# A change to a kernel

A Trainium2 kernel in Tile. Each change is traced through the code before it is run; then its result is given, and at the end why.

## The inputs

From the reference program:

~~~python
kernel_name = 'mk_gnn_ffn_d1_gnn_r8_61dbb5'
~~~

The reference program's inputs, by name, type and shape:

~~~text
x: float32 [1250, 512]
src: int32 [41250]
dst: int32 [41250]
L0_gnn_W1: float32 [128, 512]
L0_gnn_b1: float32 [128]
L0_gnn_W2: float32 [64, 128]
L0_gnn_b2: float32 [64]
L0_gnn_Wd1: float32 [128, 64]
L0_gnn_bd1: float32 [128]
L0_gnn_Wd2: float32 [256, 128]
L0_gnn_bd2: float32 [256]
L0_gnn_Wd3: float32 [512, 256]
L0_gnn_bd3: float32 [512]
L0_ffn_expert_weights: float32 [512, 2]
L0_ffn_expert_indices: int32 [512, 2]
L0_ffn_w1: float32 [8, 512, 256]
L0_ffn_w2: float32 [8, 256, 512]
~~~

## The kernel

This version passes the check below. Parts that the changes do not touch are left out, as marked.

~~~python
from contextlib import ExitStack
import concourse.bass as bass
import concourse.tile as tile
from concourse import mybir
from concourse.masks import make_identity
from concourse._compat import with_exitstack
F32 = mybir.dt.float32
F16 = mybir.dt.float16
BF16 = mybir.dt.bfloat16
U16 = mybir.dt.uint16
I32 = mybir.dt.int32
AF = mybir.ActivationFunctionType
OP = mybir.AluOpType
P = 128
LN_EPS = 1e-5
def kernel_body(tc, *args):
    nc = tc.nc
    with tc.tile_pool(name="flag", bufs=1) as pool:
        flag = pool.tile([1, 1], I32, name="flag")
        earlier = sorted_path(tc, flag, *args)
        missed = nc.values_load(flag[0:1, 0:1], min_val=0, max_val=1)
        with tc.If(missed == 1):
            general_path(tc, earlier, *args)
GN = 6
SL = 256
WIN = 896
GB = 8
SG = 16
LATE = 2
TW = 16
CAP = 160
SHARED = ((0, 1, 2, 3), (4, 5, 6, 7))
LAYER = (4, 6, 8, 10, 12)
# ... lines 34 to 56 left out
):
    nc = tc.nc
    N, D = x.shape
    E = src.shape[0]
    HID = W1T.shape[1]
    LAT = W2T.shape[1]
    D1 = Wd1T.shape[1]
    D2 = Wd2T.shape[1]
    NT = (N + P - 1) // P
    KD = D // P
    K2 = D2 // P
    TOK, TOPK = ew.shape
    TT = TOK // P
    NE, _, FF = w1.shape
    KF = FF // P
    assert HID == P and D1 == P and D == 512 and TOK == 512 and 2 * LAT == P
    NG = (N + GN - 1) // GN
    LASTG = (NG - 1) // SG * SG
    CG = (NG + 1) // 2
    NK = GN * NT
    HT = SL // P
    assert HT == 2 and CG <= P and NT <= TW and GB * NK <= 512
    assert LATE * NT % 4 == 0 and NK % 4 == 0
    def rows(t):
        return min(P, N - t * P)
    NF = N // P
    chunks = [(c, min(512, N - c)) for c in range(0, N, 512)]
    WAHEAD = 3
    MORE = 2
    REST = CAP - P
    ST = NE + len(SHARED)
# ... lines 88 to 91 left out
    const = ctx.enter_context(tc.tile_pool(name="const", bufs=1))
    big = ctx.enter_context(tc.tile_pool(name="big", bufs=1))
    wring = ctx.enter_context(tc.tile_pool(name="wring", bufs=WAHEAD))
    work = ctx.enter_context(tc.tile_pool(name="work", bufs=2))
    dram = ctx.enter_context(tc.tile_pool(name="dram", bufs=1, space=bass.MemoryType.DRAM))
    held = ctx.enter_context(tc.tile_pool(name="held", bufs=len(chunks), space=bass.MemoryType.PSUM))
    graph_only = ctx.enter_context(ExitStack())
    graph = graph_only.enter_context(tc.tile_pool(name="graph", bufs=1))
    ohp = graph_only.enter_context(tc.tile_pool(name="ohp", bufs=3))
    accs = graph_only.enter_context(tc.tile_pool(name="accs", bufs=2, space=bass.MemoryType.PSUM))
    mixed = graph_only.enter_context(tc.tile_pool(name="mixed", bufs=3, space=bass.MemoryType.PSUM))
    def held_bank(name):
        return held.tile([P, 512], F32, tag="held", name=name)
    def bank(name):
        return mixed.tile([P, 512], F32, tag="mixed", name=name)
# ... lines 107 to 109 left out
    win = graph.tile([CG, 2, WIN], I32)
    rest = []
    for c in range(2):
        starts = [min(max(slope * (c * CG + p) - half, 0), last) for p in range(CG)]
        inner = [p for p in range(CG) if 0 < starts[p] < last]
        lo, hi = inner[0], inner[0] + len(inner) // 16 * 16
        cuts = sorted({0, lo, hi, inner[-1] + 1, CG})
        for a, b in zip(cuts[:-1], cuts[1:]):
            step = starts[a + 1] - starts[a] if b - a > 1 else 0
            assert all(starts[p] == starts[a] + step * (p - a) for p in range(a, b))
# ... lines 120 to 125 left out
            else:
                rest.append(piece)
    for to, of in rest:
        nc.scalar.dma_start(out=to, in_=of)
    xs = big.tile([P, NT, D], F32)
    W1s = graph.tile([P, KD, HID], F32)
    SOON = 5
    def load_x(t, q):
        return q.dma_start(out=xs[: rows(t), t, :], in_=x[t * P : t * P + rows(t)]).ins
    for t in range(SOON):
        load_x(t, nc.sync)
        if t == 0:
            nc.sync.dma_start(out=W1s, in_=W1T.rearrange("(k p) f -> p k f", p=P))
    ews = const.tile([P, TT, TOPK], F32)
    eis = const.tile([P, TT, TOPK], I32)
    nc.sync.dma_start(out=eis, in_=ei.rearrange("(t p) k -> p t k", p=P))
    nc.sync.dma_start(out=ews, in_=ew.rearrange("(t p) k -> p t k", p=P))
    gi = const.tile([CG, 2], F32)
# ... lines 144 to 146 left out
    iota_m = const.tile([P, P], F16)
# ... lines 148 to 150 left out
    iota_n = const.tile([P, GN, NT], F16)
# ... lines 152 to 159 left out
    ident = const.tile([P, P], F32)
    make_identity(nc, ident)
    node0 = const.tile([CG, 2], F32)
    nc.vector.tensor_scalar(node0, gi, float(GN), None, op0=OP.mult)
    first = const.tile([CG, 2], F32)
    nc.vector.tensor_scalar(first, gi, float(slope), float(half), op0=OP.mult, op1=OP.subtract)
    nc.vector.tensor_scalar(first, first, 0.0, float(last), op0=OP.max, op1=OP.min)
    lead = const.tile([CG, 2, 2], F32)
    nc.vector.tensor_scalar(lead[:, 0, :], gi, -float(GN), None, op0=OP.mult)
    nc.vector.tensor_scalar(lead[:, 1, :], gi, -float(GN * TW), None, op0=OP.mult)
    ones16 = const.tile([P, 1], F16)
    nc.vector.memset(ones16, 1.0)
    ones = const.tile([P, 1], F32)
    nc.vector.memset(ones, 1.0)
    eps = const.tile([P, 1], F32)
    nc.vector.memset(eps, LN_EPS)
    warm = const.tile([P, 1], F32)
    nc.scalar.activation(warm, eps, AF.Sqrt)
    ident16 = const.tile([P, P], F16)
    nc.vector.tensor_copy(ident16, ident)
    identb = const.tile([P, P], BF16)
    nc.vector.tensor_copy(identb, ident)
    mv = const.tile([P, NT, 2], F32)
    squares = const.tile([P, NT], F32)
    nmean = const.tile([P, NT], F32)
    portion = graph.tile([P, P], F32)
    nc.vector.memset(portion, 1.0 / D)
    W1c = graph.tile([P, KD, HID + 1], F32)
    nc.vector.memset(W1c[:, :, HID:], 1.0 / D)
    deg = const.tile([P, NT], F32)
    roots = const.tile([P, 2, NT], F32)
    root, dcol = roots[:, 0], roots[:, 1]
    hs = graph.tile([P, NT, HID], F32)
    h2 = graph.tile([P, NT, LAT], F32)
    if NF < NT:
# ... lines 195 to 198 left out
        nc.vector.memset(deg[edge:, NF:], 0.0)
        nc.vector.memset(hs[edge:, NF, :], 0.0)
        nc.vector.memset(h2[edge:, NF, :], 0.0)
    lates = [graph.tile([P, SG, NK], F16, name=f"on1_{i}") for i in range(3)]
    for late in lates:
        nc.gpsimd.memset(late, 0.0)
    zero = graph.tile([P, D], F32)
    nc.gpsimd.memset(zero, 0.0)
    iota_d = graph.tile([P, 2, HT * CG, GN], F16)
    less = const.tile([CG, 2], F32)
    begin = const.tile([CG, 2], I32)
    sg = graph.tile([CG, 2, SL], I32)
    dg = graph.tile([CG, 2, SL], I32)
    gathers = []
    winh = win.bitcast(U16).rearrange("p c (w two) -> p c w two", two=2)
    for c in range(2):
        junk = graph.tile([CG, WIN], F16, tag="junk", name=f"junk{c}")
# ... lines 216 to 232 left out
        for a, to in ((dst, dg), (src, sg)):
            gathers.append(
                nc.gpsimd.indirect_dma_start(
                    out=to[:, c, :],
# ... lines 237 to 247 left out
    for t in range(SOON, NT):
        ins = load_x(t, nc.sync)
        if t == SOON:
            tc.add_manual_dep(
# ... lines 252 to 256 left out
    PER = 3
    groups = [(a, min(NT, a + PER)) for a in range(0, NT, PER)]
    HM = HID + 1
    assert NT == 3 * PER + 1 and PER * HM <= 512
    products = [held_bank(f"ph{j}") for j in range(3)]
    product_last = graph.tile([P, HM], F32)
    def center_weights():
        cm = bank("cm")[:, :HID]
        for k in range(KD):
            nc.tensor.matmul(cm, portion, W1s[:, k, :], start=(k == 0), stop=(k == KD - 1))
        nc.vector.tensor_sub(W1c[:, :, :HID], W1s, cm.unsqueeze(1).broadcast_to([P, KD, HID]))
    def statistics(t):
        r = rows(t)
        st = work.tile([P, 6], F32, tag="st", name=f"st{t}")
        nc.vector.bn_stats(st[:r], xs[:r, t, :])
        nc.vector.bn_aggr(mv[:r, t, :], st[:r])
    def made_product(t):
        if t == NT - 1:
            return product_last
        return products[t // PER][:, t % PER * HM : (t % PER + 1) * HM]
    def mean(t):
        r = rows(t)
        nc.scalar.mul(nmean[:r, t : t + 1], made_product(t)[:r, HID:], -1.0)
    def square(t):
        r = rows(t)
        junk = graph.tile([P, D], BF16, tag="square", name=f"square{t}")
        nc.scalar.activation(
            junk[:r],
            xs[:r, t, :],
            AF.Square,
            bias=nmean[:r, t : t + 1],
            accum_out=squares[:r, t : t + 1],
        )
    xTs = {}
    def turned(t):
        r = rows(t)
        pt = bank(f"pt{t}").rearrange("p (k r) -> p k r", k=KD)
        for k in range(KD):
            nc.tensor.transpose(pt[:, k, :r], xs[:r, t, k * P : (k + 1) * P], ident[:r, :r])
        xTs[t] = work.tile([P, KD, P], F32, tag="xT", name=f"xT{t}")
        nc.scalar.copy(xTs[t][:, :, :r], pt[:, :, :r])
    def product(t):
        r = rows(t)
        xT = xTs.pop(t)
        to = bank("ph_last")[:, :HM] if t == NT - 1 else made_product(t)
        for k in range(KD):
            nc.tensor.matmul(to[:r], xT[:, k, :r], W1c[:, k, :], start=(k == 0), stop=(k == KD - 1))
        if t == NT - 1:
            nc.scalar.copy(product_last[:r], to[:r])
    keys_m = graph.tile([P, 2 * CG, HT, 4], F16)
    keys_n = graph.tile([P, 2 * CG, HT, 4], F16)
    keys_d = graph.tile([P, 2, HT * CG, 2], F16)
    def keys(c):
        def new(dt, name):
            return graph.tile([CG, SL], dt, tag=name, name=f"{name}{c}")
        key_d = new(F16, "key_d")
        nc.scalar.activation(key_d, dg[:, c, :], AF.Identity, bias=lead[:, 0, c : c + 1])
        scaled = new(F32, "scaled")
        nc.scalar.activation(
            scaled, dg[:, c, :], AF.Identity, bias=lead[:, 1, c : c + 1], scale=float(TW)
        )
        return key_d, scaled
    def more_keys(c, key_d, scaled):
        def new(dt, name):
            return graph.tile([CG, SL], dt, tag=name, name=f"{name}{c}")
        hi7 = new(I32, "hi7")
        nc.vector.tensor_single_scalar(hi7, sg[:, c, :], 7, op=OP.logical_shift_right)
        key_m = new(F16, "key_m")
        nc.vector.scalar_tensor_tensor(
            key_m, hi7, float(-P), sg[:, c, :], op0=OP.mult, op1=OP.add
        )
        key_n = new(F16, "key_n")
        nc.vector.tensor_tensor(key_n, scaled, hi7, op=OP.add)
        return key_m, key_n, key_d
    def turn_keys(c, key_m, key_n, key_d):
        soon = 0 if c else SG
        def spread_out(to, pk, a, b, copy):
            view = pk[:, : HT * CG].rearrange("p (h g) -> p g h", h=HT)[:, a:b]
            copy(
                to[:, c * CG + a : c * CG + b],
                view.unsqueeze(3).broadcast_to([P, b - a, HT, 4]),
            )
        pks = []
        for key, name in ((key_m, "m"), (key_n, "n"), (key_d, "d")):
            pk = bank(f"pk{name}{c}")
            for h in range(HT):
                nc.tensor.matmul(
                    pk[:, h * CG : (h + 1) * CG],
                    key[:, h * P : (h + 1) * P],
                    ident16[:CG, :CG],
                    start=True,
                    stop=True,
                )
            pks.append(pk)
        if soon:
            spread_out(keys_m, pks[0], 0, soon, nc.scalar.copy)
            spread_out(keys_n, pks[1], 0, soon, nc.vector.tensor_copy)
        spread_out(keys_m, pks[0], soon, CG, nc.scalar.copy)
        spread_out(keys_n, pks[1], soon, CG, nc.scalar.copy)
        nc.scalar.copy(
            keys_d[:, c], pks[2][:, : HT * CG].unsqueeze(2).broadcast_to([P, HT * CG, 2])
        )
    lines = dram.tile([2, NT * P], F32, name="lines")
    drow = big.tile([P, N], F32)
    rrow = win.rearrange("p c w -> p (c w)").bitcast(F32)[0:1, :N]
    ohd = graph.tile([P, HT, 2 * CG, GN], F16)
    def degree_rows(c):
        nc.vector.tensor_tensor(
            ohd[:, :, c * CG : (c + 1) * CG].rearrange("p h g (a f) -> p h g a f", f=2),
            iota_d[:, c].rearrange("p (h g) (a f) -> p h g a f", h=HT, f=2),
            keys_d[:, c]
            .rearrange("p (h g) f -> p h g f", h=HT)
            .unsqueeze(3)
            .broadcast_to([P, HT, CG, GN // 2, 2]),
            op=OP.is_equal,
        )
    nodes = ohd.rearrange("p h g i -> p h (g i)")
    def degree_sums():
# ... lines 375 to 387 left out
        for r, ts in ((P, slice(0, NF)), (rows(NT - 1), slice(NF, NT))):
            nc.scalar.copy(deg[:r, ts], pd[:r, ts])
    def degree_inverse():
        nc.vector.reciprocal(dcol, root)
        nc.vector.tensor_mul(dcol2, dcol, dcol)
    def degree_lines():
        pt = bank("lines")
        nc.tensor.transpose(pt[: 2 * NT, :P], roots.rearrange("p a t -> p (a t)"), ident)
        turned_roots = h1T[: 2 * NT, :P]
        nc.scalar.copy(turned_roots, pt[: 2 * NT, :P])
        nc.sync.dma_start(out=lines.rearrange("a (t p) -> (a t) p", p=P), in_=turned_roots)
        nc.sync.dma_start(out=rrow, in_=lines[0:1, :N])
        nc.sync.dma_start(
            out=drow,
            in_=bass.AP(tensor=lines.tensor, offset=lines.offset + NT * P, ap=[[0, P], [1, N]]),
        )
    cuts = []
    slot = [0]
    def cut(h, parts, name, later=0):
        r, n = h.shape[0], h.free_size()
        low = work.tile([P, 512], F32, tag="low32", name=f"low{name}")[:r, :n]
        low = low.rearrange("p (a b) -> p a b", b=h.shape[2])
        nc.scalar.copy(parts[0], h)
        def middle():
            nc.vector.tensor_sub(low, h, parts[0])
            nc.scalar.copy(parts[1], low)
            cuts.append((slot[0], lambda: nc.vector.tensor_sub(parts[2], low, parts[1])))
        cuts.append((slot[0] + later, middle))
    def cut_on():
        ready = [c for c in cuts if c[0] < slot[0]][:2]
        for c in ready:
            cuts.remove(c)
            c[1]()
        slot[0] += 1
    hp = [graph.tile([P, NT, HID], BF16, name=f"hp{i}") for i in range(3)]
    scale = const.tile([P, NT], F32)
    dcol2 = const.tile([P, NT], F32)
    sd = const.tile([P, NT], F32)
    def deviations(a, b):
        if a == 0:
            nc.scalar.activation(sd[:, a:b], mv[:, a:b, 1], AF.Sqrt, bias=eps)
        else:
            nc.scalar.activation(sd[:, a:b], squares[:, a:b], AF.Sqrt, bias=eps, scale=1.0 / D)
    def scales(a, b):
        nc.vector.reciprocal(scale[:, a:b], sd[:, a:b])
        nc.vector.tensor_mul(scale[:, a:b], scale[:, a:b], dcol[:, a:b])
    def scaled_parts(j):
        ts = range(j * PER, min(NT, (j + 1) * PER))
        for t in ts:
            r = rows(t)
            nc.scalar.mul(
                hs[:r, t, :],
                made_product(t)[:r, :HID],
                scale[:r, t : t + 1],
            )
        s = slice(ts[0], ts[-1] + 1)
        cut(hs[:, s, :], [q[:, s, :] for q in hp], f"h{j}")
    T = big.tile([P, NT, NG * GN], BF16)
    supers = [(g, min(SG, NG - g)) for g in range(0, NG, SG)]
    def onehot(to, iota, key):
        n = iota.shape[1]
        j = key.shape[1]
        nc.vector.tensor_tensor(
            to.rearrange("p j (a f) -> p j a f", f=4),
            iota.rearrange("p (a f) -> p a f", f=4).unsqueeze(1).broadcast_to([P, j, n // 4, 4]),
            key.unsqueeze(2).broadcast_to([P, j, n // 4, 4]),
            op=OP.is_equal,
        )
    def source_rows(g0, ng):
        om = ohp.tile([P, SG * HT, P], F16, tag="om", name=f"om{g0}")
        km = keys_m.rearrange("p g h f -> p (g h) f")
        onehot(om[:, : ng * HT], iota_m, km[:, g0 * HT : (g0 + ng) * HT])
        return om
    def target_rows(g0, ng):
        on0 = ohp.tile([P, SG, NK], F16, tag="on0", name=f"on0_{g0}")
        onehot(on0[:, :ng], iota_n, keys_n[:, g0 : g0 + ng, 0, :])
        on1 = lates[g0 // SG % len(lates)]
        n0 = LATE * NT if g0 < LASTG else 0
        onehot(on1[:, :ng, n0:], iota_n[:, n0:], keys_n[:, g0 : g0 + ng, 1, :])
        return on0, on1
    counted = []
    def count(g0, ng, oh, at):
        om, on0, on1 = oh
        acc = accs.tile([P, 512], F32, tag="acc", name=f"acc{g0}")
        for g in range(ng):
# ... lines 473 to 482 left out
            )
        counted.append(
            nc.scalar.copy(
                T[:, :, g0 * GN : (g0 + ng) * GN],
# ... lines 487 to 490 left out
    def fill(n):
        for _ in range(min(n, len(pieces))):
            pieces.pop(0)()
    h1T = graph.tile([P, N], F32)
    h2hm = big.tile([P, NT, 2 * LAT], BF16)
    h2lo = big.tile([P, NT, LAT], BF16)
# ... lines 497 to 513 left out
    SLOW = [k * SG * GN for k in LAYER[:3]]
    slow_cuts = []
    def slow_low():
        assert len(slow_cuts) == len(SLOW)
        for s in slow_cuts:
            nc.gpsimd.tensor_sub(h2[:, s, :], h2[:, s, :], h2hm[:, s, :LAT])
    def slow_middle():
        for s in slow_cuts:
            nc.scalar.copy(h2hm[:, s, LAT:], h2[:, s, :])
    def slow_rest():
        for s in slow_cuts:
            nc.gpsimd.tensor_sub(h2lo[:, s, :], h2[:, s, :], h2hm[:, s, LAT:])
    def first_layer(c, w):
        box = {}
        def part(t):
            if t == 0:
                box["ps"] = bank(f"l1_{c}")
            spread(box["ps"], c, w, t, [(q, HID) for q in hp], t == 0, False)
            if t == NT - 1:
                nc.tensor.matmul(
                    box["ps"][:, :w], b1r, rrow[:, c : c + w], start=False, stop=True
                )
        def finish():
            nc.scalar.activation(h1T[:, c : c + w], box["ps"][:, :w], AF.Relu)
        def second():
            p2 = bank(f"p2_{c}")
            ts = range(c // P, NT if c + w == N else (c + w) // P)
            for t in ts:
                r = rows(t)
                j = (t - ts[0]) * LAT
                nc.tensor.matmul(
                    p2[:r, j : j + LAT], h1T[:, t * P : t * P + r], W2s, start=True, stop=True
                )
            for t in ts:
                r = rows(t)
                j = (t - ts[0]) * LAT
                nc.scalar.mul(h2[:r, t, :], p2[:r, j : j + LAT], dcol2[:r, t : t + 1])
            s = slice(ts[0], ts[-1] + 1)
            if c < SLOW[-1]:
                nc.scalar.copy(h2hm[:, s, :LAT], h2[:, s, :])
                slow_cuts.append(s)
            else:
                cut(h2[:, s, :], [h2hm[:, s, :LAT], h2hm[:, s, LAT:], h2lo[:, s, :]], f"g{c}", 1)
        pieces.extend([lambda t=t: part(t) for t in range(NT)])
        pieces.append(finish)
        pieces.append(second)
    sums = {}
    def second_parts(c, w, ts, thick):
        def part(t):
            if t == 0 and thick:
                sums[c] = held_bank(f"l2_{c}")
            pair = (h2hm, 2 * LAT) if thick else (h2lo, LAT)
            row0 = 0 if thick else t % 2 * LAT
            spread(sums[c], c, w, t, [pair], t == 0 and thick, t == NT - 1 and thick, row0)
        return [lambda t=t: part(t) for t in ts]
    Wd2s = const.tile([P, D2], F32)
    Wd3s = const.tile([P, K2, D], F32)
    bd3s = const.tile([P, D], F32)
    first_w, second_w = {}, {}
    def ring_of(e):
        return wring if e % (WAHEAD + MORE) < WAHEAD else wpost
    def load_first(e):
        if e < NE:
            first_w[e] = ring_of(e).tile([P, KD, FF], F32, tag="w1", name=f"w1_{e}")
            dma = nc.sync.dma_start(out=first_w[e], in_=w1[e].rearrange("(k p) f -> p k f", p=P))
            return dma.ins
    def load_second(e):
        if e < NE:
            second_w[e] = ring_of(e).tile([P, KF, D], F32, tag="w2", name=f"w2_{e}")
            dma = nc.sync.dma_start(out=second_w[e], in_=w2[e].rearrange("(k p) f -> p k f", p=P))
            return dma.ins
    def load_expert(e):
        load_first(e)
        load_second(e)
# ... lines 588 to 592 left out
    turn_keys(0, *first_keys)
    product(0)
    late_keys = keys(1)
    turned(2)
    product(1)
    made = {0: (source_rows(*supers[0]),)}
    turned(3)
    product(2)
    made[0] = (*made[0], *target_rows(*supers[0]))
    turned(4)
    product(3)
    late_keys = more_keys(1, *late_keys)
    W2s = const.tile([P, LAT], F32)
    nc.sync.dma_start(out=W2s, in_=W2T)
    Wd1s = const.tile([P, D1], F32)
    for k in range(2):
        nc.sync.dma_start(out=Wd1s[k * LAT : (k + 1) * LAT, :], in_=Wd1T)
    def column(a, n, name):
        t = const.tile([n, 1], F32, name=name)
        nc.sync.dma_start(out=t, in_=a.rearrange("(p o) -> p o", o=1))
        return t
    b1r = const.tile([1, HID], F32)
# ... lines 615 to 620 left out
    nc.sync.dma_start(
        out=bd3s, in_=bass.AP(tensor=bd3.tensor, offset=bd3.offset, ap=[[0, P], [1, D]])
    )
    def behind(ins, ins0, reason):
        tc.add_manual_dep(
            ins,
            ins0.name,
            mybir.DependencyInfo(mybir.DependencyClass.Sync, mybir.DependencyReason.DATA),
            reason=reason,
        )
    def spaced(f, *args):
        behind(f(*args), counted[-1], "spread over the counts")
    bias1 = const.tile([P, 1], F32)
    def latent_bias():
        pb = bank("pb")
        nc.tensor.matmul(pb[:, 0:1], Wd1s[:LAT], b2s, start=True, stop=True)
        nc.scalar.activation(bias1, pb[:, 0:1], AF.Identity, bias=bd1s)
    steps = "f1 f2 s1 f3 s2 s3 s8 f4 f5 f6 f7 s9 s4 s5 s6 s7"
    BL = TT * TOPK
    LC = 6
    oh = const.tile([P, BL, NE], F16)
    upto = const.tile([P, BL + 1, NE], F16)
    tri = const.tile([P, P], F16)
    every = const.tile([P, P], F16)
    ids = const.tile([P, BL], F32)
    info = const.tile([P, BL, LC], BF16)
    ranks = const.tile([P, BL, NE], F32)
    refused = const.tile([P, BL + TT], F32)
    at_row = graph.tile([P, BL, P], BF16)
    parts = const.tile([P, BL, LC, ST], BF16)
    lists = const.tile([P, LC, ST], F32)
    row = const.tile([P, 1], F32)
    place0 = const.tile([P, TT], F32)
    after0 = const.tile([P, TT], F32)
    iota_c = const.tile([P, CAP], F16)
    aside = const.tile([P, ST], F32)
    tokens = const.tile([P, ST], I32)
    targets = const.tile([P, ST], I32)
    wslot = const.tile([P, ST], F32)
    pool = nc.gpsimd
    def router_pairs():
# ... lines 662 to 690 left out
        e = const.tile([P, TT, TOPK], F32, name="e")
        diff = const.tile([P, TT], F32, name="diff")
        share = const.tile([P, TT, TOPK], F32, name="share")
        a = const.tile([P, TT], F32, name="wa")
        b = const.tile([P, TT], F32, name="wb")
# ... lines 696 to 701 left out
        def chosen(to, w, op):
            pool.tensor_single_scalar(to, diff, 0.0, op=op)
            pool.tensor_mul(to, to, w)
# ... lines 705 to 708 left out
        total = const.tile([P, TT], F32, name="total")
        twice = const.tile([P, TOPK, TT], F32, name="twice")
# ... lines 711 to 725 left out
        for i, step in enumerate((1, 2, 4)):
            to = upto[:, 1:] if step == 4 else const.tile([P, BL, NE], F16, name=f"run{i}")
# ... lines 728 to 730 left out
        base = const.tile([P, BL], F32, name="base")
# ... lines 732 to 749 left out
        for i in range(2, 5):
            pool.tensor_copy(info[:, :, i], left)
            if i < 4:
                pool.tensor_sub(left, left, info[:, :, i])
    def router_ranks():
        pr = bank("pr")[:, : BL * NE]
        nc.tensor.matmul(
            pr, every, upto[:, :BL].rearrange("p b e -> p (b e)"), start=True, stop=False
        )
        nc.tensor.matmul(pr, tri, oh.rearrange("p b e -> p (b e)"), start=False, stop=True)
        nc.scalar.copy(ranks, pr.rearrange("p (b e) -> p b e", e=NE))
    place_of = []
    def router_places():
# ... lines 763 to 768 left out
        def new(name):
            return const.tile([P, BL], F32, name=name)
# ... lines 771 to 805 left out
    def router_rows():
        at, chunk = place_of
        in_chunk = const.tile([P, BL, ST], BF16, name="in_chunk")
        for to, n, key in ((at_row, P, at), (in_chunk, ST, chunk)):
            nc.vector.tensor_tensor(
                to,
                iota_m[:, :n].unsqueeze(1).broadcast_to([P, BL, n]),
                key.unsqueeze(2).broadcast_to([P, BL, n]),
                op=OP.is_equal,
            )
        nc.vector.tensor_tensor(
            parts,
            in_chunk.unsqueeze(2).broadcast_to([P, BL, LC, ST]),
            info.unsqueeze(3).broadcast_to([P, BL, LC, ST]),
            op=OP.mult,
        )
    def router_lists():
        pl = bank("pl")
        for b in range(BL):
            nc.tensor.matmul(
                pl[:, : LC * ST],
                at_row[:, b, :],
                parts[:, b].rearrange("p c j -> p (c j)"),
                start=(b == 0),
                stop=(b == BL - 1),
            )
        nc.scalar.copy(lists, pl[:, : LC * ST].rearrange("p (c j) -> p c j", j=ST))
    def router_tokens():
        token, other = lists[:, 0], lists[:, 1]
        pool.tensor_add(token, token, other)
        pool.tensor_single_scalar(tokens, token, float(TOK), op=OP.add)
        pool.tensor_single_scalar(other, token, 0.0, op=OP.is_equal)
        pool.tensor_mul(other, other, aside)
        pool.tensor_add(token, token, lists[:, 5])
        pool.tensor_add(token, token, other)
        pool.tensor_single_scalar(targets, token, float(TOK), op=OP.add)
        pool.tensor_add(wslot, lists[:, 4], lists[:, 3])
        pool.tensor_add(wslot, wslot, lists[:, 2])
    results_d = dram.tile([TOPK * TOK + ST * P, D], F32, name="results_d")
    def clear_results(i):
        n = TOPK * TOK // CLEARS
        return nc.sync.dma_start(
            out=results_d[i * n : (i + 1) * n].rearrange("(t p) d -> p t d", p=P),
            in_=zero.unsqueeze(1).broadcast_to([P, n // P, D]),
        ).ins
    def both(f, *ts):
        return [lambda t=t: f(t) for t in ts]
    plan = {
        (0, 0): [lambda: turn_keys(1, *late_keys)] + both(product, 4) + both(turned, 5),
        (0, 2): both(statistics, 0),
        (0, 1): both(product, 5) + both(turned, 6) + both(mean, 3, 4),
        (0, 3): both(degree_rows, 0, 1) + both(statistics, 1),
        (1, 0): [degree_sums] + both(product, 6) + both(turned, 7) + both(mean, 5) + both(square, 3, 4),
        (1, 2): both(statistics, 2),
        (1, 1): both(product, 7)
        + both(turned, 8)
        + both(square, 5)
        + [lambda: deviations(*groups[0]), lambda: deviations(*groups[1])],
        (1, 3): [degree_inverse, lambda: scales(groups[0][0], groups[1][1])],
        (2, 0): both(product, 8) + both(turned, 9) + both(scaled_parts, 0) + both(mean, 6, 7),
        (2, 1): both(product, 9) + [degree_lines] + both(square, 6, 7) + both(mean, 8),
        (3, 0): both(scaled_parts, 1)
        + both(square, 8)
        + [lambda: deviations(*groups[2])]
        + both(mean, 9),
        (3, 1): both(square, 9) + [lambda: deviations(*groups[3])],
        (3, 3): [lambda: scales(groups[2][0], NT)],
        (4, 0): both(scaled_parts, 2),
        (4, 1): both(scaled_parts, 3),
        (7, 0): [router_ranks, router_places],
    }
    router_pairs()
    plan[(5, 1)] = [latent_bias]
    CLEARS = 4
    plan[(10, 1)] = [slow_low]
    plan[(13, 0)] = [slow_middle, slow_rest]
    for e in range(WAHEAD):
        plan[(3 + 2 * e, 3)] = plan.get((3 + 2 * e, 3), []) + [lambda e=e: spaced(load_first, e)]
        plan[(4 + 2 * e, 3)] = [lambda e=e: spaced(load_second, e)]
    for i in range(CLEARS):
        plan[(9 + i, 3)] = [lambda i=i: spaced(clear_results, i)]
    done = 0
    for k, (g0, ng) in enumerate(supers):
        om, on0, on1 = made.pop(k)
        for at in range(0, SG, GB):
# ... lines 891 to 895 left out
            if at < ng:
                count(g0 + at, min(GB, ng - at), (om, on0, on1), at)
            for step in plan.get((k, at // GB), ()):
                step()
            cut_on()
            if k >= LAYER[0]:
                fill(3 if k >= LAYER[1] else 4 * (k > LAYER[0] or at > 0))
            for step in plan.get((k, 2 + at // GB), ()):
                step()
        ready = min(N, (g0 + ng) * GN)
        if k + 1 in LAYER:
            first_layer(done, ready - done)
            done = ready
    c0, c1, c2 = chunks
    def add_last_bias(t):
        r = rows(t)
        pool.tensor_add(xs[:r, t, :], xs[:r, t, :], bd3s[:r])
    router_rows()
    for t in range(TT):
        add_last_bias(t)
    begun = done // P
    half = TT + 2
    fill(len(pieces))
    first_layer(done, N - done)
    last = pieces.pop()
    def thick(c, ts):
        return second_parts(*c, ts, thick=True)
    def thin(c, ts):
        return second_parts(*c, ts, thick=False)
    pieces.extend(thick(c0, range(half)) + thin(c0, range(half)))
    pieces.append(last)
    pieces.extend(thick(c0, range(half, begun)) + thin(c0, range(half, begun)))
    pieces.extend(thick(c1, range(begun)))
# ... lines 929 to 933 left out
    router_tokens()
    while cuts:
        cut_on()
    pieces.extend(thin(c0, range(begun, NT)) + thick(c0, range(begun, NT)))
    fill(len(pieces))
    graph_only.close()
    XG = 5
    YB = 4
    post = ctx.enter_context(tc.tile_pool(name="post", bufs=1, reuse_waits="tile"))
    rings = ctx.enter_context(tc.tile_pool(name="rings", bufs=XG, reuse_waits="tile"))
    ybufs = ctx.enter_context(tc.tile_pool(name="ybufs", bufs=YB, reuse_waits="tile"))
    wpost = ctx.enter_context(tc.tile_pool(name="wpost", bufs=MORE, reuse_waits="tile"))
    psum = ctx.enter_context(
        tc.tile_pool(name="psum", bufs=5, space=bass.MemoryType.PSUM, reuse_waits="tile")
    )
    def bank(name):
        return psum.tile([P, 512], F32, tag="ps", name=name)
    z, y1, y2 = {}, {}, {}
    def latent(c, w):
        z[c] = work.tile([P, 512], F32, tag="z", name=f"z{c}")
        nc.vector.tensor_mul(z[c][:, :w], sums[c][:, :w], drow[:, c : c + w])
    def decode1(c, w):
        p1 = bank(f"pd1_{c}")
        nc.tensor.matmul(p1[:, :w], Wd1s, z[c][:, :w], start=True, stop=True)
        y1[c] = work.tile([P, 512], F32, tag="y1", name=f"y1_{c}")
        nc.scalar.activation(y1[c][:, :w], p1[:, :w], AF.Relu, bias=bias1)
    def decode2(c, w):
        y2[c] = post.tile([P, K2, 512], F32, tag=f"y2_{c}", name=f"y2_{c}")
        for k in range(K2):
            p2 = bank(f"pd2_{c}_{k}")
            nc.tensor.matmul(
                p2[:, :w], Wd2s[:, k * P : (k + 1) * P], y1[c][:, :w], start=True, stop=True
            )
            nc.scalar.activation(y2[c][:, k, :w], p2[:, :w], AF.Relu, bias=bd2s[k])
    def decode3(c, t):
        r = rows(t)
        p3 = bank(f"pd3_{t}")
        for k in range(K2):
# ... lines 972 to 977 left out
            )
        nc.vector.tensor_add(xs[:r, t, :], p3[:r], xs[:r, t, :])
        if t >= TT:
            ins = nc.sync.dma_start(out=out[t * P : t * P + r, :], in_=xs[:r, t, :]).ins
            behind(ins, wanted[1], "behind rows that are wanted sooner")
    x2 = post.tile([P, TT, D], F32)
    mv2 = post.tile([P, TT, 2], F32)
    sd2 = post.tile([P, TT], F32)
    rs2 = post.tile([P, TT], F32)
    shift2 = post.tile([P, TT], F32)
    x2d = dram.tile([TOK + 1, D], F32, name="x2d")
    zeros = post.tile([1, D], F32)
# ... lines 990 to 992 left out
    def second_stats(t):
        st = work.tile([P, 6], F32, tag="st", name=f"st2_{t}")
        nc.vector.bn_stats(st, xs[:, t, :])
        nc.vector.bn_aggr(mv2[:, t, :], st)
        nc.scalar.activation(sd2[:, t : t + 1], mv2[:, t, 1:2], AF.Sqrt, bias=eps)
    def second_norm(t):
# ... lines 999 to 1007 left out
        nc.scalar.activation(
            x2[:, t, :],
            xs[:, t, :],
            AF.Identity,
            bias=shift2[:, t : t + 1],
# ... lines 1013 to 1015 left out
    def fetch(j):
        xg[j] = rings.tile([P, D], F32, tag="xg", name=f"xg{j}")
        return pool.indirect_dma_start(
            out=xg[j],
            out_offset=None,
            in_=x2d[:],
            in_offset=bass.IndirectOffsetOnAxis(ap=tokens[:, j : j + 1], axis=0),
        ).ins
    xgT = post.tile([P, KD, NE, CAP], F32)
# ... lines 1025 to 1038 left out
    def first_rows():
        for ks, copy in ((range(0, 3), nc.scalar.copy), (range(3, KD), nc.vector.tensor_copy)):
            pf = bank(f"pf{ks[0]}")[:, : len(ks) * CAP].rearrange("p (k s) -> p k s", s=CAP)
            for k in ks:
                for t in range(TT):
                    nc.tensor.matmul(
                        pf[:, k - ks[0], :],
                        x2[:, t, k * P : (k + 1) * P],
                        chosen0[:, t, :],
                        start=(t == 0),
                        stop=(t == TT - 1),
                    )
            copy(xgT[:, ks[0] : ks[-1] + 1, 0, :], pf)
    hT = {}
    def hidden(e):
        hT[e] = post.tile([P, KF, CAP], F32, tag=f"hT{e % 5}", name=f"hT{e}")
# ... lines 1055 to 1065 left out
    def results(j):
        es = (j,) if j < NE else SHARED[j - NE]
        py = bank(f"ey{j}")
# ... lines 1069 to 1074 left out
        y = ybufs.tile([P, D], F32, tag="y", name=f"y{j}")
# ... lines 1076 to 1091 left out
    between = post.tile([1, 1], F32)
    def add_results(k):
        got = post.tile([P, TT, D], F32, name="got") if k else x2
        for t in range(0, TT, 2):
# ... lines 1096 to 1099 left out
            ).ins
            wanted.append(ins)
            for j, ins0 in scattered.items():
                if k == 0 and j == NE - 1:
# ... lines 1104 to 1111 left out
    chosen0 = post.tile([P, TT, CAP], F32)
# ... lines 1113 to 1122 left out
    gelu = const.tile([P, 1], F32, name="gelu")
# ... lines 1124 to 1129 left out
            decode1(*c1)
    second_norm(TT - 1)
    queue = [j for b, es in enumerate(SHARED) for j in (es[0], NE + b, *es[1:]) if j]
    fetched, made_up = list(queue), list(queue)
    gathers = [fetch(fetched.pop(0)) for _ in range(XG)]
    for i, e in enumerate(range(WAHEAD, WAHEAD + MORE)):
        for n, f in ((1, load_first), (2, load_second)):
            behind(f(e), gathers[2 * i + n], "behind rows that are wanted sooner")
    for t in range(TT, NT):
        add_last_bias(t)
    decode2(*c1)
    fill(len(pieces) // 2)
    first_rows()
    nc.scalar.activation(gelu, eps, AF.Gelu)
    fill(len(pieces) // 2)
    def turn_next(e):
        need = {e, NE + share_of[e]}
        while need & set(made_up):
            j = made_up.pop(0)
            second_turn(j)
            if fetched:
                fetch(fetched.pop(0))
    covered = const.tile([P, 1], F32, name="covered")
    over = const.tile([P, 1], F32, name="over")
# ... lines 1154 to 1164 left out
    def first(e):
        if e + 1 < NE:
            turn_next(e + 1)
        hidden(e)
        load_first(e + WAHEAD + MORE)
# ... lines 1170 to 1181 left out
    def add(k, t):
        nc.vector.tensor_add(xs[:, t, :], xs[:, t, :], got[k][:, t, :])
    def finish(t):
        add(1, t)
        nc.sync.dma_start(out=out[t * P : (t + 1) * P, :], in_=xs[:, t, :])
    lower_after = {TT + 1: (0, 1), TT + 2: (2, 3)}
    higher_after = {TT + 3: (0, 1), TT + 4: (2, 3)}
# ... lines 1189 to 1222 left out
):
    nc = tc.nc
    def store(out, in_):
        ins = nc.sync.dma_start(out=out, in_=in_).ins
        for ins0 in earlier:
            tc.add_manual_dep(
                ins,
                ins0.name,
                mybir.DependencyInfo(mybir.DependencyClass.Sync, mybir.DependencyReason.DATA),
                reason="rows of the output",
            )
    N, D = x.shape
    E = src.shape[0]
    HID = W1T.shape[1]
    LAT = W2T.shape[1]
    D1 = Wd1T.shape[1]
    D2 = Wd2T.shape[1]
    NT = (N + P - 1) // P
    NPAD = NT * P
    KD = D // P
    K2 = D2 // P
    TOK, TOPK = ew.shape
    TT = TOK // P
    NE, _, FF = w1.shape
    KF = FF // P
    assert HID == P and D1 == P and D == 512 and TOK == 512
    def rows(t):
        return min(P, N - t * P)
    chunks = [(c, min(512, N - c)) for c in range(0, N, 512)]
    NB = 3
    WB = (N + NB - 1) // NB
    blocks = [(b * WB, min(WB, N - b * WB)) for b in range(NB)]
    WAHEAD = 3
    const = ctx.enter_context(tc.tile_pool(name="gconst", bufs=1))
    big = ctx.enter_context(tc.tile_pool(name="gbig", bufs=1))
    wring = ctx.enter_context(tc.tile_pool(name="gwring", bufs=WAHEAD))
    ohp = ctx.enter_context(tc.tile_pool(name="gohp", bufs=2))
    work = ctx.enter_context(tc.tile_pool(name="gwork", bufs=2))
    psum = ctx.enter_context(tc.tile_pool(name="gpsum", bufs=8, space=bass.MemoryType.PSUM))
    def bank(name):
        return psum.tile([P, 512], F32, tag="ps", name=name)
    EC = (E + P - 1) // P
# ... lines 1265 to 1267 left out
    edges_i = const.tile([P, 2, EC], I32)
# ... lines 1269 to 1281 left out
    iota = const.tile([P, NPAD], F16)
# ... lines 1283 to 1285 left out
    ident = const.tile([P, P], F32)
    make_identity(nc, ident)
    ones = const.tile([P, P], F32)
    nc.vector.memset(ones, 1.0)
    eps = const.tile([P, 1], F32)
    nc.vector.memset(eps, LN_EPS)
    edges = const.tile([P, 2, EC], F32)
    nc.vector.tensor_copy(edges, edges_i)
    xs = big.tile([P, NT, D], F32)
    NF = N // P
    nc.sync.dma_start(out=xs[:, :NF, :], in_=x[: NF * P].rearrange("(t p) d -> p t d", p=P))
    if NF < NT:
        nc.sync.dma_start(out=xs[: rows(NF), NF, :], in_=x[NF * P :])
    W1s = const.tile([P, KD, HID], F32)
    nc.scalar.dma_start(out=W1s, in_=W1T.rearrange("(k p) f -> p k f", p=P))
    W2s = const.tile([P, LAT], F32)
    nc.scalar.dma_start(out=W2s, in_=W2T)
    Wd1s = const.tile([LAT, D1], F32)
    nc.scalar.dma_start(out=Wd1s, in_=Wd1T)
    Wd2s = const.tile([P, D2], F32)
    nc.scalar.dma_start(out=Wd2s, in_=Wd2T)
    Wd3s = const.tile([P, K2, D], F32)
    nc.scalar.dma_start(out=Wd3s, in_=Wd3T.rearrange("(k p) f -> p k f", p=P))
    def column(a, n, name):
        t = const.tile([n, 1], F32, name=name)
        nc.scalar.dma_start(out=t, in_=a.rearrange("(p o) -> p o", o=1))
        return t
# ... lines 1313 to 1316 left out
    bd3s = const.tile([P, D], F32)
    nc.scalar.dma_start(
        out=bd3s, in_=bass.AP(tensor=bd3.tensor, offset=bd3.offset, ap=[[0, P], [1, D]])
    )
    ews = const.tile([P, TT, TOPK], F32)
    nc.scalar.dma_start(out=ews, in_=ew.rearrange("(t p) k -> p t k", p=P))
    eis = const.tile([P, TT, TOPK], I32)
    nc.scalar.dma_start(out=eis, in_=ei.rearrange("(t p) k -> p t k", p=P))
    expert_w = {}
    def load_expert(e):
        if e < NE:
            a = wring.tile([P, KD, FF], F32, tag="w1", name=f"w1_{e}")
            nc.sync.dma_start(out=a, in_=w1[e].rearrange("(k p) f -> p k f", p=P))
            b = wring.tile([P, KF, D], F32, tag="w2", name=f"w2_{e}")
            nc.sync.dma_start(out=b, in_=w2[e].rearrange("(k p) f -> p k f", p=P))
            expert_w[e] = (a, b)
    for e in range(WAHEAD):
        load_expert(e)
    def normalised(t, r, name):
        st = work.tile([P, 6], F32, tag="st", name=f"{name}st{t}")
        nc.vector.bn_stats(st[:r], xs[:r, t, :])
        mv = work.tile([P, 2], F32, tag="mv", name=f"{name}mv{t}")
        nc.vector.bn_aggr(mv[:r], st[:r])
        sd = work.tile([P, 1], F32, tag="sd", name=f"{name}sd{t}")
        nc.scalar.activation(sd[:r], mv[:r, 1:2], AF.Sqrt, bias=eps[:r])
        rs = work.tile([P, 1], F32, tag="rs", name=f"{name}rs{t}")
        nc.vector.reciprocal(rs[:r], sd[:r])
        xn = work.tile([P, D], F32, tag="xn", name=f"{name}xn{t}")
        nc.vector.tensor_scalar(
            xn[:r], xs[:r, t, :], mv[:r, 0:1], rs[:r], op0=OP.subtract, op1=OP.mult
        )
        return xn
    def transposed(xn, r, to, name):
        pt = bank(name).rearrange("p (k r) -> p k r", k=KD)
        for k in range(KD):
            nc.tensor.transpose(pt[:, k, :r], xn[:r, k * P : (k + 1) * P], ident[:r, :r])
        nc.scalar.copy(to, pt[:, :, :r])
    hs = big.tile([P, NT, HID], F32)
    def first_product(t):
        r = rows(t)
        xn = normalised(t, r, "a")
        xT = work.tile([P, KD, P], F32, tag="xT", name=f"xT{t}")
        transposed(xn, r, xT[:, :, :r], f"pt{t}")
        ph = bank(f"ph{t}")
        for k in range(KD):
            nc.tensor.matmul(
                ph[:r, :HID], xT[:, k, :r], W1s[:, k, :], start=(k == 0), stop=(k == KD - 1)
            )
        nc.scalar.copy(hs[:r, t, :], ph[:r, :HID])
        nc.gpsimd.tensor_add(xs[:r, t, :], xs[:r, t, :], bd3s[:r])
    for t in range(NT):
        first_product(t)
    T = big.tile([P, NT, N], F32)
    nc.vector.memset(T, 0.0)
    with tc.For_i(0, EC, 1) as j:
        ohs = ohp.tile([P, NPAD], F16, name="ohs")
        nc.vector.tensor_scalar(ohs, iota, edges[:, 0, bass.ds(j, 1)], None, op0=OP.is_equal)
        ohd = ohp.tile([P, NPAD], F16, name="ohd")
# ... lines 1375 to 1382 left out
    degp = big.tile([P, NPAD], F32)
# ... lines 1384 to 1392 left out
    def inverse_root(to, ps, name):
        n = to.shape[1]
        sq = work.tile([P, 512], F32, tag="sq", name=name)
        nc.scalar.activation(sq[:, :n], ps[:, :n], AF.Sqrt)
        nc.vector.reciprocal(to, sq[:, :n])
    dcol = const.tile([P, NT], F32)
# ... lines 1399 to 1404 left out
    drow = big.tile([P, N], F32)
# ... lines 1406 to 1409 left out
    def spread(h, m, c, w, name):
        ps = bank(name)
        for t in range(NT):
            r = rows(t)
            nc.tensor.matmul(
                ps[:m, :w], h[:r, t, :m], T[:r, t, c : c + w], start=(t == 0), stop=(t == NT - 1)
            )
        u = work.tile([P, 512], F32, tag="u", name=f"u{name}")
        nc.vector.tensor_mul(u[:m, :w], ps[:m, :w], drow[:m, c : c + w])
        return u
    for t in range(NT):
        r = rows(t)
        nc.vector.tensor_scalar(hs[:r, t, :], hs[:r, t, :], dcol[:r, t : t + 1], None, op0=OP.mult)
    h1T = big.tile([P, N], F32)
    h2 = big.tile([P, NT, LAT], F32)
    for c, w in chunks:
        u = spread(hs, HID, c, w, f"l1_{c}")
        nc.scalar.activation(h1T[:, c : c + w], u[:, :w], AF.Relu, bias=b1s)
        for t in range(c // P, (c + w + P - 1) // P):
# ... lines 1429 to 1436 left out
    eif = const.tile([P, TT * TOPK], F32)
    nc.vector.tensor_copy(eif, eis.rearrange("p t k -> p (t k)"))
    cw = const.tile([P, NE, TT], F32)
    for e in range(NE):
        m = work.tile([P, TT, TOPK], F32, tag="cm", name=f"cm{e}")
# ... lines 1442 to 1450 left out
    def decode(c, w):
        u = spread(h2, LAT, c, w, f"l2_{c}")
        zT = work.tile([LAT, 512], F32, tag="zT", name=f"zT{c}")
# ... lines 1454 to 1456 left out
        y1 = work.tile([P, 512], F32, tag="y1", name=f"y1_{c}")
        nc.scalar.activation(y1[:, :w], p1[:, :w], AF.Relu, bias=bd1s)
        y2 = work.tile([P, K2, 512], F32, tag="y2", name=f"y2_{c}")
# ... lines 1460 to 1465 left out
        for t in range(c // P, (c + w + P - 1) // P):
            r = rows(t)
            p3 = bank(f"pd3_{t}")
            for k in range(K2):
# ... lines 1470 to 1475 left out
                )
            nc.vector.tensor_add(xs[:r, t, :], p3[:r], xs[:r, t, :])
            if t >= TT:
                store(out[t * P : t * P + r, :], xs[:r, t, :])
    x2T = big.tile([P, KD, TOK], F32)
    def second_norm():
        for t in range(TT):
            xn = normalised(t, P, "b")
            transposed(xn, P, x2T[:, :, t * P : (t + 1) * P], f"qt{t}")
    def expert(e):
        hT = work.tile([P, KF, TOK], F32, tag="hT", name=f"hT{e}")
# ... lines 1487 to 1498 left out
    def combine(e, hT):
        for t in range(TT):
# ... lines 1501 to 1509 left out
            nc.vector.scalar_tensor_tensor(
                xs[:, t, :], py, cw[:, e, t : t + 1], xs[:, t, :], op0=OP.mult, op1=OP.add
            )
            if e == NE - 1:
                store(out[t * P : (t + 1) * P, :], xs[:, t, :])
    decode(*chunks[0])
    second_norm()
# ... lines 1517 to 1524 left out
_TRANSPOSED = {"L0_gnn_W1", "L0_gnn_W2", "L0_gnn_Wd1", "L0_gnn_Wd2", "L0_gnn_Wd3"}
_INS = [
# ... lines 1527 to 1531 left out
def kernel(**inputs):
# ... lines 1533 to 1539 left out
    for name in _INS:
# ... lines 1541 to 1543 left out
        args.append(
            nc.dram_tensor(f"in_{name}_dram", a.shape, _mybir.dt.from_np(a.dtype), kind="ExternalInput").ap()
        )
    shape = _np.shape(inputs["x"])
    args.append(nc.dram_tensor("out_dram", shape, _mybir.dt.float32, kind="ExternalOutput").ap())
# ... lines 1549 to 1553 left out
~~~

## The check

Each version is built for the chip and then run in the instruction-level simulator with its race detector on. The run must end, and the outputs must be finite and agree with the reference within bounds. A version can fail by a data race, a semaphore race, a deadlock, NaN or inf, wrong values, a read of memory that it has not written, or a refusal by the build. The simulator fills memory that was never written with NaN and refuses most reads of bytes that still belong to an earlier tile. Tile gives a tile its slot at its first write; tiles of one tag take their slots in the order in which the code first writes them, while other ready work may be reordered; a deadlock over slots is found when the kernel is built.

## Change 1, to the kernel above

~~~diff
--- before.py
+++ after.py
@@ -403,7 +403,7 @@
         )
     cuts = []
     slot = [0]
-    def cut(h, parts, name, later=0):
+    def cut(h, parts, name, later=0, last_later=0):
         r, n = h.shape[0], h.free_size()
         low = work.tile([P, 512], F32, tag="low32", name=f"low{name}")[:r, :n]
         low = low.rearrange("p (a b) -> p a b", b=h.shape[2])
@@ -411,7 +411,7 @@
         def middle():
             nc.vector.tensor_sub(low, h, parts[0])
             nc.scalar.copy(parts[1], low)
-            cuts.append((slot[0], lambda: nc.vector.tensor_sub(parts[2], low, parts[1])))
+            cuts.append((slot[0] + last_later, lambda: nc.vector.tensor_sub(parts[2], low, parts[1])))
         cuts.append((slot[0] + later, middle))
     def cut_on():
         ready = [c for c in cuts if c[0] < slot[0]][:2]
@@ -441,7 +441,7 @@
                 scale[:r, t : t + 1],
             )
         s = slice(ts[0], ts[-1] + 1)
-        cut(hs[:, s, :], [q[:, s, :] for q in hp], f"h{j}")
+        cut(hs[:, s, :], [q[:, s, :] for q in hp], f"h{j}", j < 2, j == 0)
     T = big.tile([P, NT, NG * GN], BF16)
     supers = [(g, min(SG, NG - g)) for g in range(0, NG, SG)]
     def onehot(to, iota, key):
@@ -850,6 +850,9 @@
         ).ins
     def both(f, *ts):
         return [lambda t=t: f(t) for t in ts]
+    def add_last_bias(t):
+        r = rows(t)
+        pool.tensor_add(xs[:r, t, :], xs[:r, t, :], bd3s[:r])
     plan = {
         (0, 0): [lambda: turn_keys(1, *late_keys)] + both(product, 4) + both(turned, 5),
         (0, 2): both(statistics, 0),
@@ -857,11 +860,13 @@
         (0, 3): both(degree_rows, 0, 1) + both(statistics, 1),
         (1, 0): [degree_sums] + both(product, 6) + both(turned, 7) + both(mean, 5) + both(square, 3, 4),
         (1, 2): both(statistics, 2),
-        (1, 1): both(product, 7)
+        (1, 1): [lambda: deviations(*groups[0])]
+        + both(product, 7)
         + both(turned, 8)
         + both(square, 5)
-        + [lambda: deviations(*groups[0]), lambda: deviations(*groups[1])],
-        (1, 3): [degree_inverse, lambda: scales(groups[0][0], groups[1][1])],
+        + [lambda: deviations(*groups[1])],
+        (1, 3): [degree_inverse, lambda: scales(*groups[0])],
+        (2, 2): [lambda: scales(*groups[1])],
         (2, 0): both(product, 8) + both(turned, 9) + both(scaled_parts, 0) + both(mean, 6, 7),
         (2, 1): both(product, 9) + [degree_lines] + both(square, 6, 7) + both(mean, 8),
         (3, 0): both(scaled_parts, 1)
@@ -869,15 +874,17 @@
         + [lambda: deviations(*groups[2])]
         + both(mean, 9),
         (3, 1): both(square, 9) + [lambda: deviations(*groups[3])],
-        (3, 3): [lambda: scales(groups[2][0], NT)],
+        (3, 3): [lambda: scales(*groups[2])],
+        (4, 2): [lambda: scales(*groups[3])],
         (4, 0): both(scaled_parts, 2),
         (4, 1): both(scaled_parts, 3),
-        (7, 0): [router_ranks, router_places],
+        (5, 0): [router_ranks, router_places],
     }
     router_pairs()
     plan[(5, 1)] = [latent_bias]
     CLEARS = 4
     plan[(10, 1)] = [slow_low]
+    plan[(12, 1)] = both(lambda t: add_last_bias(t), *range(TT))
     plan[(13, 0)] = [slow_middle, slow_rest]
     for e in range(WAHEAD):
         plan[(3 + 2 * e, 3)] = plan.get((3 + 2 * e, 3), []) + [lambda e=e: spaced(load_first, e)]
@@ -907,11 +914,8 @@
             first_layer(done, ready - done)
             done = ready
     c0, c1, c2 = chunks
-    def add_last_bias(t):
-        r = rows(t)
-        pool.tensor_add(xs[:r, t, :], xs[:r, t, :], bd3s[:r])
     router_rows()
-    for t in range(TT):
+    for t in range(TT, NT):
         add_last_bias(t)
     begun = done // P
     half = TT + 2
@@ -1135,8 +1139,6 @@
     for i, e in enumerate(range(WAHEAD, WAHEAD + MORE)):
         for n, f in ((1, load_first), (2, load_second)):
             behind(f(e), gathers[2 * i + n], "behind rows that are wanted sooner")
-    for t in range(TT, NT):
-        add_last_bias(t)
     decode2(*c1)
     fill(len(pieces) // 2)
     first_rows()
~~~

### Trace

1. The diff, hunk by hunk.
- `cut` gains `last_later=0`. The third part is queued at `slot[0] + last_later`. It touches the `low32` tag (pool `work`, bufs=2) and `parts[2]`.
- `scaled_parts` passes `j < 2` as `later` and `j == 0` as `last_later`. It touches `hp[1]`, `hp[2]`.
- `add_last_bias` is defined ahead of `plan`. It touches `xs`, `bd3s` and GpSimd.
- `deviations(*groups[0])` moves to the front of (1, 1).
- `scales` is split: group 0 at (1, 3), group 1 at (2, 2), group 2 at (3, 3), group 3 at (4, 2).
- `router_ranks, router_places` move from (7, 0) to (5, 0). A `mixed` bank is involved.
- (12, 1) gets `add_last_bias` for tiles 0..3. The loop after `router_rows()` now takes `range(TT, NT)`, and the later loop is removed.

2. Order of plan keys. In each `k`, `plan.get((k, at // GB))` runs, then `cut_on()`, `fill`, and `plan.get((k, 2 + at // GB))`. So the order is (k,0), (k,2), (k,1), (k,3). `slot[0]` is 2k at (k,0) and 2k+1 at (k,1), since `cut_on` raises it once per half. The assert `NT == 3 * PER + 1` gives NT = 10, and groups are (0,3), (3,6), (6,9), (9,10).

3. `deviations(*groups[0])` reads `mv[:, 0:3, 1]`. Are all three columns written before it? `statistics` runs for tile 0 at (0,2), tile 1 at (0,3) and tile 2 at (1,2). By step 2, (1,2) precedes (1,1). Tiles 0..2 have 128 rows, so all partitions are written. `deviations(*groups[1])` stays behind `square(5)`.

4. `scales` reads `sd` and `dcol`. `degree_inverse` at (1,3) is listed before `scales(*groups[0])`. Consumers of `scale`:
- `scaled_parts(0)` at (2,0) follows (1,3).
- `scaled_parts(1)` at (3,0) follows (2,2); `sd[:, 3:6]` is from (1,1).
- `scaled_parts(2)` at (4,0) follows (3,3); `sd[:, 6:9]` is from (3,0).
- `scaled_parts(3)` at (4,1) follows (4,2), because (4,2) comes between (4,0) and (4,1); `sd[:, 9:10]` is from (3,1).
The ranges 0:3, 3:6, 6:9, 9:10 cover the same ten columns as before, and `dcol[:, a:b]` is complete from (1,3). No column of `scale` is read ahead of its write.

5. Do the new keys collide or get overwritten? The later assignments hit (5,1), (10,1), (12,1), (13,0), (3,3), (5,3), (7,3), (4,3), (6,3), (8,3) and (9..12, 3). The (3,3) entry is extended through `plan.get`. Neither (2,2), (4,2), (5,0) nor (12,1) is among the overwritten keys.

6. The cuts by hand. The booleans add as 0 and 1.
- Slot 4, (2,0): j0 is queued, middle at 5. `cut_on` needs `c[0] < slot[0]`: nothing at 4, nothing at 5.
- Slot 6, (3,0): j1 is queued, middle at 7. `cut_on` at 6 runs j0 middle, which appends j0 last at 6+1 = 7. List: j1 middle 7, j0 last 7.
- Slot 7: nothing.
- Slot 8, (4,0): j2 is queued with middle at 8. `cut_on` takes the first two: j1 middle (appends j1 last at 8), then j0 last. List: j2 middle 8, j1 last 8.
- Slot 9, (4,1): j3 is queued with middle at 9. `cut_on` runs j2 middle (appends j2 last at 9) and j1 last. List: j3 middle 9, j2 last 9.
- Slot 10, (5,0): j3 middle (appends j3 last at 10), j2 last.
- Slot 11, (5,1): j3 last.

7. Is any `hp` column read by `spread` before its third part is traced? The first-layer pieces enter after k=3. At k=4, at=0 the amount is 4*False = 0. After the `cut_on` of slot 9, `fill(4)` traces t=0..3. `hp[2]` for tiles 0..2 is written at slot 8, and tile 3 (j1) at slot 9, just ahead. Slot 10's `fill(4)` traces t=4..7: tiles 4, 5 are from slot 9, and tiles 6, 7 (j2) got middle at slot 9 and last at slot 10. Slot 11's `fill(4)` traces t=8, 9, `finish`, `second`: tile 8 is done at 10, tile 9 has its last part at slot 11, before the fill. The margin is zero halves for tiles 3, 6, 7 and 9, yet `cut_on()` stands before `fill` in the loop, so each read follows its write.

8. `low32` has two slots. Can three tiles be live together? First writes are in `middle`: low0 at slot 6, low1 at slot 8, low2 at 9, low3 at 10. At slot 8 low1 is written while low0 is still needed: two live. The last read of low0 also comes at slot 8, so low2 at slot 9 takes its slot. At slot 9 low2 is written before `j1 last` reads low1: two live. Low3 at slot 10 takes low1's slot, with low2 still live. The `work.tile` call for low2 does happen while low0 and low1 are both unfinished, but a slot is given at the first write, and every release needed by a first write comes from instructions traced earlier. There is no cycle. The `g` cuts begin only for `c >= SLOW[-1]` = 768, long after.

9. Source data of the delayed cuts: `middle` reads `hs` and `parts[0]`. `hs` columns are written once, by `scaled_parts` of their own group, and nothing printed rewrites them. The same values enter the subtraction later.

10. Router at (5,0). `router_ranks` reads `every`, `upto`, `oh`, `tri`; `router_pairs()` is called before the loop. Its deciding lines, and those of `router_places`, are partly left out. Between (5,0) and (7,0) the traced work is `latent_bias`, weight loads, counts and first-layer pieces, none of which prints a write to `ranks`, `ids`, `info` or `refused`. A PE wait on GpSimd here is a delay on earlier work, not a cycle.

11. Banks at (5,0): `mixed` has three. `l1_0` is open from the slot 9 fill; `pr` takes a second and is released by `nc.scalar.copy(ranks, ...)`. `pb` at (5,1) takes a third or reuses one. `p2_0` at the slot 11 fill then finds `pr` released by an earlier copy. The accumulations of `pr` and `l1_0` sit in different banks, so the `first_mm` clearing in the Trainium skill's PSUM page, which covers a 2 KiB bank and the written quadrants, does not reach across.

12. `add_last_bias`. `plan[(13, 0)]` must execute for `slow_rest`, so k=12 exists and (12,1) runs. Tiles 0..3 are added once there; tiles 4..9 once in `range(TT, NT)`. Earlier reads of `xs` (transposes, `bn_stats`, `square`) end at (3,1); `bd3s` is loaded before the loop. Both operands are F32 in SBUF on GpSimd, which is legal. `second_stats` and `decode3` are called later, so the sum remains (x + bias) + p3. Does moving tiles 4..9 ahead of `graph_only.close()` hit recycled memory? `xs` is in `big` and `bd3s` in `const`, neither closed. The removed loop carried no explicit wait; the `behind` edges refer to gathers and remain. `pool` and `rows` exist where the function is now defined.

13. Weighing. No fault follows from the printed lines. The riskiest new access is the read of `hp[2]` for tiles 3, 6 and 7 right after the delayed subtraction, closed by `cut_on()` standing ahead of `fill(...)`; next is low2's reuse of low0's slot, closed by `j0 last` at slot 8. A small doubt stays with the unseen lines of `router_places`. The forecast is that the version passes.

Verdict before the run: it passes the check (chance of passing: 91 in 100).

### Result

The version passed the check. It also gave the right result on a Trainium2 chip.

## Why change 1 passed

A near version read memory that it had not written, or went out of bounds:

~~~text
RuntimeError: Attempt to read data for sbuf tensor hp2_209 (id: 53) accessed memory that's uninitialized
~~~

From that version to this one:

~~~diff
--- before.py
+++ after.py
@@ -875,6 +875,8 @@
         + both(mean, 9),
         (3, 1): both(square, 9) + [lambda: deviations(*groups[3])],
-        (4, 2): [lambda: scales(groups[2][0], NT)],
-        (4, 1): both(scaled_parts, 2, 3),
+        (3, 3): [lambda: scales(*groups[2])],
+        (4, 2): [lambda: scales(*groups[3])],
+        (4, 0): both(scaled_parts, 2),
+        (4, 1): both(scaled_parts, 3),
         (5, 0): [router_ranks, router_places],
     }
~~~

What could most easily have broken is a `part(t)` traced before the third cut of its group has written `hp[2]`. Tracing order counts, because a read traced ahead of its write has no producer to wait for. This rule comes from the code and the message.

The passing version calls `scaled_parts` for group 2 at (4, 0), queueing its middle at 8. `cut_on` at slot 9 runs it and queues the last at 9. Slot 10 runs that last before `fill` traces tiles 4 to 7. Group 3's last runs at slot 11, ahead of tile 9.

The near version has `(4, 1): both(scaled_parts, 2, 3)`. Both middles are queued at 9, fail `c[0] < slot[0]` at slot 9, and run at slot 10 as the two allowed by `[:2]`. Their lasts, queued at 10, wait for slot 11, while the slot 10 `fill` already reads tiles 6 and 7. The message names `hp2_209` as uninitialized; those two tiles are the likely read. The lines that prevent it are `(4, 0): both(scaled_parts, 2)` and its supply, `(3, 3): [lambda: scales(*groups[2])]`.

The trace in hindsight. The forecast was right. Steps 6 and 7 decided it; their slot counts recount correctly, including the zero margin for tiles 3, 6, 7 and 9.

Step 9 is false in "`hs` columns are written once": when `NF < NT`, `nc.vector.memset(hs[edge:, NF, :], 0.0)` also writes the last column, before `scaled_parts`.

Step 10's list, "the traced work is `latent_bias`, weight loads, counts and first-layer pieces", leaves out the cuts: group 2's last and group 3's middle at slot 10, group 3's last at slot 11.

Step 13 is false in calling the read of `hp[2]` for tiles 6 and 7 a new access after a delayed subtraction. Group 2 gets no delay, and its middle and last ran at slots 9 and 10 before the change too. Of tiles 3, 6 and 7, only tile 3 lost margin: group 1's last moved from slot 8 to slot 9.

Steps 7, 10 and 12 rested partly on left-out lines of `spread`, `router_pairs`, `router_places`, `decode3` and `second_norm`. The pass settles the doubt over `router_places` at (5, 0).

To carry over. When work that feeds a delayed queue is moved between plan slots, replay the queue with its strict `<` test and two-per-call limit, and check that the last write of every tile is traced before the `fill` that reads it.
